# Moving the second layer's softmax normalisation from VectorE to GpSimd in the pipelined two-layer GAT and graph-convolution kernel

A Trainium2 kernel in raw Bass, reviewed for correctness before it was run.

## The reference

~~~python
import numpy as np
import jax
import jax.numpy as jnp
def _softmax(x, axis=-1):
    return jax.nn.softmax(x, axis=axis)
def _gelu(x):
    return jax.nn.gelu(x, approximate=True)
def _silu(x):
    return jax.nn.silu(x)
def _sigmoid(x):
    return jax.nn.sigmoid(x)
def _layernorm(x, axis=-1, eps=1e-05):
    m = jnp.mean(x, axis=axis, keepdims=True)
    v = jnp.var(x, axis=axis, keepdims=True)
    return (x - m) / jnp.sqrt(v + eps)
def _scatter_add(tgt, idx, src, axis=0):
    return tgt.at[idx].add(src)
def _segment_sum(src, seg, n):
    return jax.ops.segment_sum(src, seg, n)
kernel_name = 'mk_adj_preln_d2_adj_r2_21fa0e'
def setup_inputs(seed: int=0):
    np.random.seed(seed)
    _w = jnp.asarray
    def _rec_inputs():
        import jax
        import jax.numpy as jnp
        _gk = jax.random.key(seed)
        x = -1.394e-06 + 0.9999 * jax.random.normal(jax.random.fold_in(_gk, 1), (64, 128, 256), jnp.float32)
        _a = jax.random.bernoulli(jax.random.fold_in(_gk, 2), 0.015625, (64, 128, 128))
        adj = _a.astype(jnp.int32)
        return (x, adj)
    x, adj = _rec_inputs()
    def _L0_gnn_setup():
        import jax, jax.numpy as jnp
        import numpy as np
        NEG_INF = -1000000000.0
        NEG_SLOPE = 0.2
        def gat_layer(x, mask, W, a_src, a_dst, bias, concat):
            B, N, _ = x.shape
            H, F = a_src.shape
            xl = (x @ W).reshape(B, N, H, F)
            asrc = jnp.einsum('bnhf,hf->bnh', xl, a_src)
            adst = jnp.einsum('bnhf,hf->bnh', xl, a_dst)
            e = jax.nn.leaky_relu(asrc[:, :, None, :] + adst[:, None, :, :], NEG_SLOPE)
            e = jnp.where(mask[..., None], e, NEG_INF)
            attn = jax.nn.softmax(e, axis=1)
            out = jnp.einsum('bsdh,bshf->bdhf', attn, xl)
            if concat:
                out = out.reshape(B, N, H * F)
            else:
                out = out.mean(axis=2)
            return out + bias
        key = jax.random.key(seed)
        ks = jax.random.split(key, 10)
        B, N, Din, Fh, H, Dout = (8, 512, 256, 128, 4, 256)
        s = 0.05
        return {'adj': jax.random.randint(ks[0], (B, N, N), 0, 2, dtype=jnp.int32), 'x': jax.random.normal(ks[1], (B, N, Din), dtype=jnp.float32), 'W1': jax.random.normal(ks[2], (Din, H * Fh), dtype=jnp.float32) * s, 'att_src1': jax.random.normal(ks[3], (H, Fh), dtype=jnp.float32) * s, 'att_dst1': jax.random.normal(ks[4], (H, Fh), dtype=jnp.float32) * s, 'b1': jax.random.normal(ks[5], (H * Fh,), dtype=jnp.float32) * s, 'W2': jax.random.normal(ks[6], (H * Fh, Dout), dtype=jnp.float32) * s, 'att_src2': jax.random.normal(ks[7], (1, Dout), dtype=jnp.float32) * s, 'att_dst2': jax.random.normal(ks[8], (1, Dout), dtype=jnp.float32) * s, 'b2': jax.random.normal(ks[9], (Dout,), dtype=jnp.float32) * s}
    _L0_gnn_all = _L0_gnn_setup()
    _L0_gnn_in = {k: v for k, v in _L0_gnn_all.items() if k in ('W1', 'att_src1', 'att_dst1', 'b1', 'W2', 'att_src2', 'att_dst2', 'b2')}
    del _L0_gnn_all
    def _L1_gnn_setup():
        import jax, jax.numpy as jnp
        import numpy as np
        B, N, D = (32, 128, 256)
        DIR = 2
        NUM_LABELS = 16
        key = jax.random.key(seed)
        k1, k2, k3, k4 = jax.random.split(key, 4)
        feature = jax.random.normal(k1, (B, N, D), dtype=jnp.float32)
        graph = jax.random.randint(k2, (B, N, N), 0, NUM_LABELS, dtype=jnp.int64)
        weights = jax.random.normal(k3, (DIR, D, D), dtype=jnp.float32) * (1.0 / np.sqrt(D))
        stdv = 1.0 / np.sqrt(D)
        bias = jax.random.uniform(k4, (NUM_LABELS, D), dtype=jnp.float32, minval=-stdv, maxval=stdv)
        return {'feature': feature, 'graph': graph, 'weights': weights, 'bias': bias}
    _L1_gnn_all = _L1_gnn_setup()
    _L1_gnn_in = {k: v for k, v in _L1_gnn_all.items() if k in ('weights', 'bias')}
    del _L1_gnn_all
    return {'x': x, 'adj': adj, 'L0_gnn_W1': _L0_gnn_in['W1'], 'L0_gnn_att_src1': _L0_gnn_in['att_src1'], 'L0_gnn_att_dst1': _L0_gnn_in['att_dst1'], 'L0_gnn_b1': _L0_gnn_in['b1'], 'L0_gnn_W2': _L0_gnn_in['W2'], 'L0_gnn_att_src2': _L0_gnn_in['att_src2'], 'L0_gnn_att_dst2': _L0_gnn_in['att_dst2'], 'L0_gnn_b2': _L0_gnn_in['b2'], 'L1_gnn_weights': _L1_gnn_in['weights'], 'L1_gnn_bias': _L1_gnn_in['bias']}
def reference(x, adj, L0_gnn_W1, L0_gnn_att_src1, L0_gnn_att_dst1, L0_gnn_b1, L0_gnn_W2, L0_gnn_att_src2, L0_gnn_att_dst2, L0_gnn_b2, L1_gnn_weights, L1_gnn_bias):
    import jax
    import jax.numpy as jnp
    def _L0_gnn_ref(adj, x, W1, att_src1, att_dst1, b1, W2, att_src2, att_dst2, b2):
        import jax, jax.numpy as jnp
        import numpy as np
        NEG_INF = -1000000000.0
        NEG_SLOPE = 0.2
        def gat_layer(x, mask, W, a_src, a_dst, bias, concat):
            B, N, _ = x.shape
            H, F = a_src.shape
            xl = (x @ W).reshape(B, N, H, F)
            asrc = jnp.einsum('bnhf,hf->bnh', xl, a_src)
            adst = jnp.einsum('bnhf,hf->bnh', xl, a_dst)
            e = jax.nn.leaky_relu(asrc[:, :, None, :] + adst[:, None, :, :], NEG_SLOPE)
            e = jnp.where(mask[..., None], e, NEG_INF)
            attn = jax.nn.softmax(e, axis=1)
            out = jnp.einsum('bsdh,bshf->bdhf', attn, xl)
            if concat:
                out = out.reshape(B, N, H * F)
            else:
                out = out.mean(axis=2)
            return out + bias
        B, N, _ = adj.shape
        mask = (adj > 0) | jnp.eye(N, dtype=bool)[None]
        h = jax.nn.elu(gat_layer(x, mask, W1, att_src1, att_dst1, b1, concat=True))
        h = gat_layer(h, mask, W2, att_src2, att_dst2, b2, concat=False)
        return h
    def _L1_gnn_ref(feature, graph, weights, bias):
        import jax, jax.numpy as jnp
        import numpy as np
        B, N, D = (32, 128, 256)
        DIR = 2
        NUM_LABELS = 16
        out = feature + jnp.einsum('bni,doi->bno', feature, weights)
        out = out + jnp.take(bias, graph, axis=0).sum(axis=2)
        return out
    h = jnp.maximum(_layernorm(x, axis=-1), 0.0)
    x = x + _L0_gnn_ref(adj, h, L0_gnn_W1, L0_gnn_att_src1, L0_gnn_att_dst1, L0_gnn_b1, L0_gnn_W2, L0_gnn_att_src2, L0_gnn_att_dst2, L0_gnn_b2)
    h = jnp.maximum(_layernorm(x, axis=-1), 0.0)
    x = x + _L1_gnn_ref(h, adj, L1_gnn_weights, L1_gnn_bias)
    return x
_drawn_inputs = setup_inputs
def setup_inputs(seed=0):
    import zlib
    import numpy as np
    out = dict(_drawn_inputs(seed))
    spreads = {}
    factors = {'L0_gnn_att_src1': 7.131,
     'L0_gnn_att_dst1': 28.811,
     'L0_gnn_b1': 3.056,
     'L0_gnn_att_src2': 7.971,
     'L0_gnn_att_dst2': 36.413,
     'L0_gnn_b2': 2.821}
    for name, (base, spread) in spreads.items():
        noise = np.random.default_rng([zlib.crc32(name.encode()), seed]).standard_normal(out[name].shape)
        drawn = base * np.exp(spread * noise) if base else spread * noise
        out[name] = jnp.asarray(drawn.astype(out[name].dtype))
    for name, factor in factors.items():
        out[name] = (out[name] * factor).astype(out[name].dtype)
    return out
~~~

## The kernel before

This version passed the check below.

Parts that the change does not touch are left out, as marked.

~~~python
import concourse.bass as bass
from concourse import mybir
from contextlib import ExitStack
def gat_graphconv_block(
    nc: bass.Bass,
    x: bass.AP,
    adj: bass.AP,
    W1: bass.AP,
    att_src1: bass.AP,
    att_dst1: bass.AP,
    b1: bass.AP,
    W2: bass.AP,
    att_src2: bass.AP,
    att_dst2: bass.AP,
    b2: bass.AP,
    W3: bass.AP,
    label_bias: bass.AP,
    out: bass.AP,
):
    F32 = mybir.dt.float32
    F32R = mybir.dt.float32r
    BF16 = mybir.dt.bfloat16
    I32 = mybir.dt.int32
    ALU = mybir.AluOpType
    ACT = mybir.ActivationFunctionType
    AX = mybir.AxisListType
    G, N, D = x.shape
    LABELS = label_bias.shape[0]
    H, FH = att_src1.shape
    HF = H * FH
    KD = D // 128
    KH = HF // 128
    C2 = D + 2
    SLOPE = 0.2
    EXTRA = 4.0
    HUGE = 3.0e38
    EPS = 1e-5
    NEG = -float(2 ** 32)
    LO = 32
    ROWS = LO + 8
    ROWS1 = 32
    ONES = 64
    CW = 72
    TURN = 4
    AHEAD = 8
# ... lines 46 to 70 left out
    with ExitStack() as ctx:
        def sb(name, shape, dt=F32):
            return ctx.enter_context(nc.sbuf_tensor(name, shape, dt))
        def pb(name, shape):
            return ctx.enter_context(nc.psum_tensor(name, shape, F32))
        def sem(name):
            return ctx.enter_context(nc.semaphore(name))
# ... lines 78 to 158 left out
        rhs2 = two("rhs2", [128, 128], F32R)
        L2 = two("L2", [128, 128])
        nmax2 = two("nmax2", [128, 1])
        sum2 = two("sum2", [128, 1])
        rsum2 = two("rsum2", [128, 1])
        P2 = two("P2", [128, 128])
        PT2 = two("PT2", [128, 128])
        h2n = two("h2n", [128, D])
# ... lines 167 to 203 left out
        s_xl2, s_ab2hi, s_n0col, s_ab2, s_xl2sb = sem("xl2"), sem("ab2hi"), sem("n0col"), sem("ab2_done"), sem("xl2_sb")
        s_R2, s_rows2, s_z2, s_sc2, s_max2, s_exp2, s_rsum2, s_P2 = (
            sem(n) for n in ("R2", "rows2_sb", "z2", "extra2", "max2", "exp2", "rsum2_done", "P2_done"))
        s_P2T, s_PT2, s_attn2, s_x2, s_bn2, s_mv2, s_rs2a, s_rs2, s_h2n = (
            sem(n) for n in ("P2T", "PT2_sb", "attn2", "x2", "bn2_done", "mv2_done", "rs2a", "rs2", "h2n_done"))
        s_T2, s_h2hi, s_h2lo, s_fin, s_out, s_stored = (
# ... lines 210 to 213 left out
        FIX = LABELS
        STORES = 16 * (G // 2)
# ... lines 216 to 219 left out
        def copied(g, p):
            return 8 * (g - p % 2) + 16
        @block.sync
        def _(sp):
            def load(g, p):
                if p % 2:
                    return
                if after(g, 4):
                    sp.wait_ge(s_n0, g - 2)
                    sp.wait_ge(s_bn1, g - 2)
                sp.dma_start(of_graph(x_all, g, D, 2).rearrange("n (g c) -> n g c", g=2),
                             x_v[:, bass.ds(g, 2), :]).then_inc(s_x[p // 2], 16)
                sp.dma_start(of_graph(adj_all, g, N, 2).rearrange("n (g c) -> n g c", g=2),
                             adj_v[:, bass.ds(g, 2), :]).then_inc(s_adj[p // 2], 16)
            def spread_src1(g, p):
                sp.wait_ge(s_lo1, g + 1)
                sp.dma_start(rhs1[p][ONES:ONES + 3, :, :].bitcast(F32),
                             lhs1[p][LO - 2 * H:LO + H, :].bitcast(F32)).then_inc(s_src1[p % 2], 16)
            def spread_src2(g, p):
                sp.wait_ge(s_rows2, g + 1)
                sp.dma_start(rhs2[p][ONES:ONES + 2, :].bitcast(F32), lhs2[p][2:4, :].bitcast(F32)).then_inc(s_src2[p % 2], 16)
            def store(g, p):
                if p % 2 == 0:
                    return
                sp.wait_ge(s_out, g + 1)
                sp.dma_start(out_v[:, bass.ds(g - 1, 2), :],
                             of_graph(x_all, g - 1, D, 2).rearrange("n (g c) -> n g c", g=2)).then_inc(s_stored, 16)
            pipeline(sp, [(store, 8), (load, -6), (spread_src1, -1), (spread_src2, 2)])
            sp.wait_ge(s_label, 1)
            largest = sp.value_load(top_int[0:1, 0:1], min_val=0, max_val=LABELS - 1)
            sp.wait_ge(s_stored, STORES)
            with sp.If(largest > 1):
                sp.dma_start(bias_bc[:, :, :], label_bias.unsqueeze(0).broadcast_to([128, LABELS, D])).then_inc(s_biasdma, 16)
                with sp.Fori(0, G) as g:
                    sp.wait_ge(s_fixed, FIX * (g + 1))
                    sp.dma_start(out_v[:, bass.ds(g, 1), :],
                                 of_graph(x_all, g, D).rearrange("n (g c) -> n g c", g=1)).then_inc(s_restored, 16)
                sp.wait_ge(s_restored, 16 * G)
        @block.gpsimd
        def _(pool):
            pool.memset(ident[:, :], 0.0).then_inc(s_ident, 1)
            pool.memset(off_diag[:, :], NEG).then_inc(s_ident, 1)
            pool.memset(minus_half[:, :], -0.5).then_inc(s_ident, 1)
            pool.memset(eps_col[:, :], EPS).then_inc(s_ident, 1)
            pool.wait_ge(s_ident, 4)
            pool.affine_select(out=ident[:, :], in_=ident[:, :], compare_op=ALU.not_equal, fill=1.0,
                               base=0, pattern=[[-1, 128]], channel_multiplier=1).then_inc(s_ident, 1)
            pool.affine_select(out=off_diag[:, :], in_=off_diag[:, :], compare_op=ALU.not_equal, fill=0.0,
                               base=0, pattern=[[-1, 128]], channel_multiplier=1).then_inc(s_ident, 1)
            def inverse_std1(g, p):
                if p % 2:
                    return
                pool.wait_ge(s_mv1, g + 2)
                if after(g, 4):
                    pool.wait_ge(s_hn, g - 2)
                pool.tensor_tensor(ve1[:, p:p + 2], mv1[:, p:p + 2, 1], eps_col[:, :], ALU.add).then_inc(s_rs1a, 2)
                pool.wait_ge(s_rs1a, g + 2)
                pool.tensor_tensor(rstd1[:, p:p + 2], ve1[:, p:p + 2], minus_half[:, :], ALU.pow).then_inc(s_rs1, 2)
            def split_h1(g, p):
                pool.wait_ge(s_h1hi, g + 1)
                if after(g, 2):
                    pool.wait_ge(s_xl2, g - 1)
                pool.tensor_tensor(h1_lo[p][:, :, :].rearrange("p a b -> p (a b)"), h1[p][:, :],
                                   h1_hi[p][:, :, :].rearrange("p a b -> p (a b)").bitcast(F32),
                                   ALU.subtract).then_inc(s_h1lo, 1)
            def inverse_std2(g, p):
                pool.wait_ge(s_mv2, g + 1)
                if after(g, 2):
                    pool.wait_ge(s_h2n, g - 1)
                pool.tensor_tensor(ve2[p][:, :], mv2[p][:, 1:2], eps_col[:, 0:1], ALU.add).then_inc(s_rs2a, 1)
                pool.wait_ge(s_rs2a, g + 1)
                pool.tensor_tensor(rstd2[p][:, :], ve2[p][:, :], minus_half[:, 0:1], ALU.pow).then_inc(s_rs2, 1)
            def normalise1(g, p):
                pool.wait_ge(s_rsum1, g + 1)
                if after(g, 2):
                    pool.wait_ge(s_PT, g - 1)
                pool.tensor_tensor(P1[p][:, :, :], L1[p][:, :, :],
                                   rsum1[p][:, :].unsqueeze(2).broadcast_to([128, H, 128]), ALU.mult).then_inc(s_P1, 1)
            def low_h(g, p):
                pool.wait_ge(s_hThi, g + 1)
                if after(g, 2):
                    pool.wait_ge(s_xl1, g - 1)
                pool.tensor_tensor(hT_lo[p][:, :, :], hT_f[p][:, :, :], hT_hi[p][:, :, :].bitcast(F32),
                                   ALU.subtract).then_inc(s_hTlo, 1)
            def low_h2(g, p):
                pool.wait_ge(s_h2hi, g + 1)
                if after(g, 2):
                    pool.wait_ge(s_fin, g - 1)
                pool.tensor_tensor(h2T_lo[p][:, :, :], h2T_f[p][:, :, :], h2T_hi[p][:, :, :].bitcast(F32),
                                   ALU.subtract).then_inc(s_h2lo, 1)
            def mask_off_diagonal(g, p):
                if p % 2:
                    return
                pool.wait_ge(s_ident, 6)
                pool.wait_ge(s_n0, g + 2)
                pair = of_graph(mask_all, g, N, 2).rearrange("p (g d) -> p g d", g=2)
                pool.tensor_tensor(pair, pair, off_diag[:, :].unsqueeze(1).broadcast_to([128, 2, 128]),
                                   ALU.mult).then_inc(s_mask, 2)
            def add_bias2(g, p):
                if first(g):
                    pool.wait_ge(s_less, 1)
                pool.wait_ge(s_hn, g + 1)
                pool.tensor_tensor(of_graph(x_all, g, D), of_graph(x_all, g, D), b2_bc[:, :], ALU.add).then_inc(s_xb, 1)
            def low_w1(g, p):
                if not first(g):
                    return
                pool.wait_ge(s_w1hi, 1)
                pool.tensor_tensor(w1_lo[:, :, :], w1_f[:, :, :], w1_hi[:, :, :].bitcast(F32), ALU.subtract).then_inc(s_w1lo, 1)
            def low_w2(g, p):
                if not first(g):
                    return
                pool.wait_ge(s_w2hi, 1)
                pool.tensor_tensor(w2_lo[:, :, 0:D], w2_f[:, :, :], w2_hi[:, :, 0:D].bitcast(F32),
                                   ALU.subtract).then_inc(s_w2lo, 1)
            pipeline(pool, [(add_bias2, 2), (low_h, -2), (inverse_std2, 4), (inverse_std1, -3), (mask_off_diagonal, -2), (low_h2, 5),
                            (normalise1, 0), (split_h1, 1), (low_w1, -3), (low_w2, 0)])
        @block.scalar
        def _(act):
            act.dma_start(w1_f[:, :, :], W1.rearrange("(k p) n -> p k n", p=128)).then_inc(s_w1dma, 16)
            for j, a in enumerate((att_src1, att_dst1)):
                act.dma_start(rows_in[:, j, :], a.rearrange("h f -> (h f)").unsqueeze(0)).then_inc(s_rowsdma, 16)
            act.dma_start(rows_in[:, 2, :], b1.unsqueeze(0)).then_inc(s_rowsdma, 16)
            act.dma_start(w2_f[:, :, :], W2.rearrange("(k p) n -> p k n", p=128)).then_inc(s_w2dma, 16)
            for j, a in enumerate((att_src2, att_dst2)):
                act.dma_start(att2_bc[:, j, :], a.broadcast_to([128, D])).then_inc(s_w2dma, 16)
            act.dma_start(b2_bc[:, :], b2.unsqueeze(0).broadcast_to([128, D])).then_inc(s_w2dma, 16)
            for j in range(2):
                act.dma_start(w3_f[:, j, :, :], W3[j].rearrange("(k o) i -> o k i", o=128)).then_inc(s_w3dma, 16)
            act.dma_start(lab[:, :, :], label_bias[0:2, :].unsqueeze(0)).then_inc(s_labdma, 16)
            def place_label_rows(g, p):
                if not first(g):
                    return
                act.wait_ge(s_consts, 1)
                act.wait_ge(s_w3ready, 2)
                for j in range(2):
                    act.dma_start(label_rows[LO * j:LO * j + 2, :].bitcast(F32),
                                  lab_parts[:, 2 * j:2 * j + 2, :].bitcast(F32)).then_inc(s_labrow, 16)
            def no_edges(g, p):
                if p % 2 == 0:
                    act.wait_ge(s_adj[p // 2], landed(g, p))
                act.activation(of_graph(mask_all, g, N), of_graph(adj_all, g, N), ACT.Relu, bias=1.0, scale=-1.0,
                               accum_out=of_graph(n0_all, g, 1)).then_inc(s_n0, 1)
            def relu_h(g, p):
                act.wait_ge(s_T0, g + 1)
                if after(g, 2):
                    act.wait_ge(s_hTlo, g - 1)
                    act.wait_ge(s_xl1, g - 1)
                psum = pH[:, 0:D].rearrange("p (k n) -> p k n", k=KD)
                act.activation(hT_f[p][:, :, :], psum, ACT.Relu)
                act.activation(hT_hi[p][:, :, :], psum, ACT.Relu).then_inc(s_hThi, 1)
            def score_rows1(g, p):
                act.wait_ge(s_R1, g + 1)
                if after(g, 2):
                    act.wait_ge(s_z1, g - 1)
                act.activation(lhs1[p][0:ROWS1, :], pH[0:ROWS1, 0:128], ACT.Copy).then_inc(s_rows1, 1)
            def extra1(g, p):
                act.wait_ge(s_z1, g + 1)
                if after(g, 2):
                    act.wait_ge(s_P1, g - 1)
                act.activation(L1[p][:, :, :].rearrange("p h s -> p (h s)"), pZ[:, :], ACT.Relu, scale=EXTRA).then_inc(s_sc1, 1)
            def exp1(g, p):
                act.wait_ge(s_max1, g + 1)
                for h in range(H):
                    last = act.activation(L1[p][:, h, :], L1[p][:, h, :], ACT.Exp, bias=nmax1[p][:, h:h + 1], scale=-1.0,
                                          accum_out=sum1[p][:, h:h + 1])
                last.then_inc(s_exp1, 1)
            def copy_PT1(g, p):
                act.wait_ge(s_PT, g + 1)
                if after(g, 2):
                    act.wait_ge(s_attn1, g - 1)
                act.activation(PT1[p][:, :, :].rearrange("p h s -> p (h s)"), pA[:, :], ACT.Copy).then_inc(s_PT1, 1)
            def elu_exp(g, p):
                if first(g):
                    act.wait_ge(s_consts, 1)
                act.wait_ge(s_attn1, g + 1)
                if after(g, 2):
                    act.wait_ge(s_h1, g - 1)
                act.activation(elu_e[p][:, :], pA[:, :], ACT.Exp, bias=minus_one).then_inc(s_E, 1)
            def score_rows2(g, p):
                act.wait_ge(s_R2, g + 1)
                if after(g, 4):
                    act.wait_ge(s_fin, g - 3)
                act.activation(lhs2[p][0:ROWS, :], pC[p][0:ROWS, 0:128], ACT.Copy).then_inc(s_rows2, 1)
            def extra2(g, p):
                act.wait_ge(s_z2, g + 1)
                if after(g, 2):
                    act.wait_ge(s_P2, g - 1)
                act.activation(L2[p][:, :], pC[p][:, 0:128], ACT.Relu, scale=EXTRA).then_inc(s_sc2, 1)
            def exp2(g, p):
                act.wait_ge(s_max2, g + 1)
                act.activation(L2[p][:, :], L2[p][:, :], ACT.Exp, bias=nmax2[p][:, :], scale=-1.0,
                               accum_out=sum2[p][:, :]).then_inc(s_exp2, 1)
            def copy_PT2(g, p):
                act.wait_ge(s_P2T, g + 1)
                if after(g, 2):
                    act.wait_ge(s_attn2, g - 1)
                act.activation(PT2[p][:, :], pC[p][:, 0:128], ACT.Copy).then_inc(s_PT2, 1)
            def relu_h2(g, p):
                act.wait_ge(s_T2, g + 1)
                if after(g, 2):
                    act.wait_ge(s_h2lo, g - 1)
                    act.wait_ge(s_fin, g - 1)
                psum = pH[:, 0:D].rearrange("p (k n) -> p k n", k=KD)
                act.activation(h2T_f[p][:, :, :], psum, ACT.Relu)
                act.activation(h2T_hi[p][:, :, :], psum, ACT.Relu).then_inc(s_h2hi, 1)
            def high_h1(g, p):
# ... lines 426 to 453 left out
        def _(dve):
# ... lines 455 to 474 left out
            for p in range(2):
                dve.tensor_copy(rhs1[p][:, :, :], row_marks[:, 0:H].unsqueeze(2).broadcast_to([128, H, 128]))
                dve.tensor_copy(rhs2[p][:, :], row_marks[:, H:H + 1].broadcast_to([128, 128]))
                dve.tensor_copy(lhs1[p][:, :], row_marks[:, H + 2:H + 3].broadcast_to([128, 128]))
            for p in range(TURN):
                dve.tensor_copy(lhs2[p][:, :], row_marks[:, H + 1:H + 2].broadcast_to([128, 128]))
            for p in range(2):
                link(dve.memset(ab2[p][:, 0:LO + 1:LO].bitcast(F32), 1.0))
            dve.tensor_copy(ident_bf[:, 0:1], ident[:, 0:1]).then_inc(s_consts, 1)
            def weigh_w1_src(g, p):
# ... lines 485 to 488 left out
                link(dve.tensor_tensor(w1_att[:, 0, :].rearrange("p (k n) -> p k n", k=KD), w1_f[:, :, :],
                                       pA[:, :].unsqueeze(1).broadcast_to([128, KD, HF]), ALU.mult))
                dve.tensor_reduce(w1_scores[:, 0, :], w1_att[:, 0, :].rearrange("p (m f) -> p m f", f=FH), AX.X, ALU.add)
            def weigh_w1_dst(g, p):
# ... lines 493 to 495 left out
                link(dve.tensor_tensor(w1_att[:, 1, :].rearrange("p (k n) -> p k n", k=KD), w1_f[:, :, :],
                                       pZ[:, :].unsqueeze(1).broadcast_to([128, KD, HF]), ALU.mult))
                link(dve.tensor_reduce(w1_scores[:, 1, :], w1_att[:, 1, :].rearrange("p (m f) -> p m f", f=FH), AX.X, ALU.add))
                cols = w1_scores[:, :, :].rearrange("p j (k h) -> p k j h", k=KD)
# ... lines 500 to 507 left out
            def weigh_w2_src(g, p):
# ... lines 509 to 511 left out
                link(dve.tensor_tensor(w2_att[:, 0, :].rearrange("p (k n) -> p k n", k=KH), w2_f[:, :, :],
                                       att2_bc[:, 0, :].unsqueeze(1).broadcast_to([128, KH, D]), ALU.mult))
                dve.tensor_reduce(w2_scores[:, 0, :], w2_att[:, 0, :].rearrange("p (k n) -> p k n", k=KH), AX.X, ALU.add)
            def weigh_w2_dst(g, p):
                if not first(g):
                    return
                link(dve.tensor_tensor(w2_att[:, 1, :].rearrange("p (k n) -> p k n", k=KH), w2_f[:, :, :],
                                       att2_bc[:, 1, :].unsqueeze(1).broadcast_to([128, KH, D]), ALU.mult))
                link(dve.tensor_reduce(w2_scores[:, 1, :], w2_att[:, 1, :].rearrange("p (k n) -> p k n", k=KH), AX.X, ALU.add))
                scores = w2_scores[:, :, :].rearrange("p j k -> p k j")
                link(dve.tensor_copy(w2_hi[:, :, D:C2], scores))
                dve.tensor_tensor(w2_lo[:, :, D:C2], scores, w2_hi[:, :, D:C2].bitcast(F32), ALU.subtract).then_inc(s_w2ready, 1)
            def take_off_excess(g, p):
# ... lines 525 to 528 left out
                for j in range(2):
                    dve.tensor_copy(rhs2[j][0:1, :], pY[0:1, D:D + 1].broadcast_to([1, 128]))
                link(dve.tensor_tensor(b2_bc[:, :], b2_bc[:, :], pY[:, 0:D], ALU.add))
                for j in range(2):
                    last = dve.tensor_tensor(rhs2[j][LO:LO + 1, :], pY[LO:LO + 1, D:D + 1].broadcast_to([1, 128]),
                                             excess_high[LO:LO + 1, :].bitcast(F32).broadcast_to([1, 128]), ALU.subtract)
                last.then_inc(s_less, 1)
            def sum_w3(g, p):
# ... lines 537 to 544 left out
            def label_terms(g, p):
# ... lines 546 to 548 left out
                dve.tensor_tensor(lab_f[:, 1, :], lab[:, 0, :], lab[:, 1, :], ALU.subtract)
                link(dve.tensor_scalar(lab_f[:, 0, :], lab[:, 1, :], float(N), None, ALU.mult))
                link(dve.tensor_copy(lab_parts[:, 0:2, :], lab_f[:, :, :]))
                dve.tensor_tensor(lab_parts[:, 2:4, :], lab_f[:, :, :], lab_parts[:, 0:2, :].bitcast(F32),
# ... lines 553 to 560 left out
            def stats1(g, p):
# ... lines 562 to 566 left out
                dve.bn_stats(bn1[:, p, :], of_graph(x_all, g, D)).then_inc(s_bn1, 1)
            def release1(g, p):
                if p % 2 == 0:
                    return
                if after(g, 5):
                    dve.wait_ge(s_hn, g - 3)
                dve.wait_ge(s_bn1, g + 1)
            def release2(g, p):
                if after(g, 2):
                    dve.wait_ge(s_h2n, g - 1)
            def aggregate1(g, p):
                if p % 2 == 0:
                    return
                dve.wait_ge(s_ident, 6)
                dve.wait_ge(s_bn1, g + 1)
                dve.bn_aggr(mv1[:, p - 1, :], bn1[:, p - 1, :])
                dve.bn_aggr(mv1[:, p, :], bn1[:, p, :]).then_inc(s_mv1, 2)
            def largest_labels(g, p):
                if p % 2 == 0:
                    return
                dve.wait_ge(s_n0, g + 1)
                dve.tensor_reduce(of_graph(top_label, (g - 1) // 2, 1), of_graph(adj_all, g - 1, N, 2),
                                  AX.X, ALU.max).then_inc(s_top, 1)
            def largest_of_rows(g, p):
                if not isinstance(g, int) or g != G - 1:
                    return
                dve.wait_ge(s_top, G // 2)
                dve.tensor_reduce(top[:, :], top_label[:, :], AX.X, ALU.max).then_inc(s_top, 1)
            def largest_label(g, p):
                if not isinstance(g, int) or g != G - 1:
                    return
                dve.wait_ge(s_toprow, 1)
                link(dve.tensor_reduce(top_row[:, :], pX[0:1, 0:128], AX.X, ALU.max))
                dve.tensor_copy(top_int[:, :], top_row[:, :]).then_inc(s_label, 1)
            def layer_norm1(g, p):
                dve.wait_ge(s_rs1, g + 1)
                if after(g, 2):
                    dve.wait_ge(s_T0, g - 1)
                dve.tensor_scalar(hn[p][:, :], of_graph(x_all, g, D), mv1[:, p, 0:1], rstd1[:, p:p + 1],
                                  ALU.subtract, ALU.mult).then_inc(s_hn, 1)
            def layer_norm2(g, p):
                dve.wait_ge(s_rs2, g + 1)
                if after(g, 2):
                    dve.wait_ge(s_T2, g - 1)
                dve.tensor_scalar(h2n[p][:, :], of_graph(x_all, g, D), mv2[p][:, 0:1], rstd2[p][:, :],
                                  ALU.subtract, ALU.mult).then_inc(s_h2n, 1)
            def low_rows1(g, p):
                dve.wait_ge(s_rows1, g + 1)
                dve.tensor_tensor(lhs1[p][LO:LO + ROWS1, :], pH[0:ROWS1, 0:128], lhs1[p][0:ROWS1, :].bitcast(F32),
                                  ALU.subtract).then_inc(s_lo1, 1)
            def features1(g, p):
                dve.wait_ge(s_xl1, g + 1)
                if after(g, 2):
                    dve.wait_ge(s_attn1, g - 1)
                if first(g):
                    dve.wait_ge(s_b1, 1)
                dve.tensor_tensor(xl[p][:, :], pX[:, :], b1_bc[:, :], ALU.add).then_inc(s_xlsb, 1)
            def leaky1(g, p):
                dve.wait_ge(s_ident, 6)
                dve.wait_ge(s_sc1, g + 1)
                for h in range(H):
                    last = dve.tensor_tensor_reduce(L1[p][:, h, :], pZ[:, h * 128:(h + 1) * 128], L1[p][:, h, :], -SLOPE, HUGE,
                                                    ALU.add, ALU.min, nmax1[p][:, h:h + 1])
                last.then_inc(s_max1, 1)
            def recip1(g, p):
                dve.wait_ge(s_exp1, g + 1)
                dve.reciprocal(rsum1[p][:, :], sum1[p][:, :]).then_inc(s_rsum1, 1)
            def elu_max(g, p):
                dve.wait_ge(s_E, g + 1)
                if after(g, 2):
                    dve.wait_ge(s_h1lo, g - 1)
                dve.scalar_tensor_tensor(h1[p][:, :], elu_e[p][:, :], 1.0, pA[:, :], ALU.min, ALU.max).then_inc(s_h1, 1)
            def high_scores2(g, p):
                dve.wait_ge(s_xl2, g + 1)
                if after(g, 2):
                    dve.wait_ge(s_R2, g - 1)
                dve.tensor_copy(ab2[p][:, 2:LO + 3:LO], pY[:, D:C2]).then_inc(s_ab2hi, 1)
            def zero_counts(g, p):
                dve.wait_ge(s_n0, g + 1)
                if after(g, 2):
                    dve.wait_ge(s_R2, g - 1)
                dve.tensor_copy(ab2[p][:, 1:LO + 2:LO], of_graph(n0_all, g, 1).broadcast_to([128, 2])).then_inc(s_n0col, 1)
            def low_scores2(g, p):
                dve.wait_ge(s_ab2hi, g + 1)
                dve.tensor_tensor(ab2[p][:, 3:LO + 4:LO], pY[:, D:C2], ab2[p][:, 2:LO + 3:LO].bitcast(F32),
                                  ALU.subtract).then_inc(s_ab2, 1)
            def leaky2(g, p):
                dve.wait_ge(s_ident, 6)
                dve.wait_ge(s_sc2, g + 1)
                dve.tensor_tensor_reduce(L2[p][:, :], pC[p][:, 0:128], L2[p][:, :], -SLOPE, HUGE,
                                         ALU.add, ALU.min, nmax2[p][:, :]).then_inc(s_max2, 1)
            def recip2(g, p):
                dve.wait_ge(s_exp2, g + 1)
                dve.reciprocal(rsum2[p][:, :], sum2[p][:, :]).then_inc(s_rsum2, 1)
            def normalise2(g, p):
                dve.wait_ge(s_rsum2, g + 1)
                if after(g, 2):
                    dve.wait_ge(s_P2T, g - 1)
                dve.tensor_scalar(P2[p][:, :], L2[p][:, :], rsum2[p][:, :], None, ALU.mult).then_inc(s_P2, 1)
            def residual1(g, p):
                dve.wait_ge(s_attn2, g + 1)
                dve.wait_ge(s_xb, g + 1)
                dve.tensor_tensor(of_graph(x_all, g, D), pC[p][:, 0:D], of_graph(x_all, g, D), ALU.add).then_inc(s_x2, 1)
            def stats2(g, p):
                dve.wait_ge(s_ident, 6)
                dve.wait_ge(s_x2, g + 1)
                dve.bn_stats(bn2[p][:, :], of_graph(x_all, g, D)).then_inc(s_bn2, 1)
            def aggregate2(g, p):
                dve.wait_ge(s_ident, 6)
                dve.wait_ge(s_bn2, g + 1)
                dve.bn_aggr(mv2[p][:, :], bn2[p][:, :]).then_inc(s_mv2, 1)
            def residual2(g, p):
                dve.wait_ge(s_fin, g + 1)
                dve.wait_ge(s_h2n, g + 1)
                dve.tensor_tensor(of_graph(x_all, g, D), pF[:, 0:D], of_graph(x_all, g, D), ALU.add).then_inc(s_out, 1)
            pipeline(dve, [(weigh_w2_dst, 0), (high_scores2, 3), (zero_counts, 3), (take_off_excess, 2), (low_scores2, 3),
                           (weigh_w1_src, -2), (features1, 1), (layer_norm2, 5), (sum_w3, 1), (recip2, 4), (recip1, 1),
                           (elu_max, 2), (normalise2, 4), (low_rows1, -1), (release1, -4), (layer_norm1, -2), (leaky1, 0),
                           (aggregate1, -4), (residual2, 7), (residual1, 4), (weigh_w1_dst, -2),
                           (largest_labels, 3), (split_w3, 3), (weigh_w2_src, -2), (stats2, 4), (release2, 4),
                           (label_terms, 2), (stats1, -5), (aggregate2, 4), (leaky2, 3), (largest_of_rows, 3),
                           (largest_label, 6)])
            dve.wait_ge(s_label, 1)
            labelled = dve.value_load(top_int[0:1, 0:1], min_val=0, max_val=LABELS - 1)
            with dve.If(labelled > 1):
                for j in range(LABELS - 2):
                    link(dve.memset(label_no[:, j:j + 1], float(j + 2)))
                dve.wait_ge(s_biasdma, 16)
                dve.tensor_tensor(bias_bc[:, 2:, :], bias_bc[:, 2:, :],
                                  bias_bc[:, 1:2, :].broadcast_to([128, LABELS - 2, D]), ALU.subtract).then_inc(s_diff, 1)
                dve.wait_ge(s_diff, 1)
                with dve.Fori(0, G) as g:
                    dve.tensor_tensor(is_label[:, :, :], of_graph(adj_all, g, N).unsqueeze(1).broadcast_to([128, LABELS - 2, N]),
                                      label_no[:, :].unsqueeze(2).broadcast_to([128, LABELS - 2, N]),
                                      ALU.is_equal).then_inc(s_fixed, 1)
                    dve.wait_ge(s_fixed, FIX * g + 1)
                    dve.tensor_reduce(label_count[:, :], is_label[:, :, :], AX.X, ALU.add).then_inc(s_fixed, 1)
                    for j in range(LABELS - 2):
                        dve.wait_ge(s_fixed, FIX * g + 2 + j)
                        dve.scalar_tensor_tensor(of_graph(x_all, g, D), bias_bc[:, j + 2, :], label_count[:, j:j + 1],
                                                 of_graph(x_all, g, D), ALU.mult, ALU.add).then_inc(s_fixed, 1)
        @block.tensor
        def _(pe):
            pe.wait_ge(s_one, 1)
            pe.wait_ge(s_rowsdma, 48)
            for j, spread in enumerate((pA, pZ, pY)):
                pe.matmul(spread[:, :], one_row[:, :], rows_in[:, j, :], start=True, stop=True).then_inc(s_spread, 1)
            pe.wait_ge(s_consts, 2)
            def transpose_w3(g, p):
                if not first(g):
                    return
                pe.wait_ge(s_w3ready, 1)
                for ki in range(KD):
                    for ko in range(KD):
                        mm = pe.transpose(pF[:, ki * D + ko * 128:ki * D + (ko + 1) * 128],
                                          w3_f[:, 0, ko, ki * 128:(ki + 1) * 128], ident[:, :])
                mm.then_inc(s_w3T, 1)
            def sum_w2(g, p):
                if not first(g):
                    return
                pe.wait_ge(s_w2ready, 1)
                pe.wait_ge(s_b1, 1)
                for k in range(KH):
                    pe.matmul(pY[:, 0:D], minus_ones[:, :], w2_f[:, k, :], start=(k == 0), stop=(k == KH - 1))
                for k in range(2 * KH):
                    mm = pe.matmul(pY[:, D:D + 1], minus_ones[:, :], w2_scores[:, k // KH, k % KH:k % KH + 1],
                                   start=(k == 0), stop=(k == 2 * KH - 1))
                mm.then_inc(s_w2sum, 1)
            def transpose_h(g, p):
                pe.wait_ge(s_hn, g + 1)
                if after(g, 7):
                    pe.wait_ge(s_h2hi, g - 6)
                elif g:
                    pe.wait_ge(s_lo1, g)
                for k in range(KD):
                    mm = pe.transpose(pH[:, k * 128:(k + 1) * 128], hn[p][:, k * 128:(k + 1) * 128], ident[:, :])
                mm.then_inc(s_T0, 1)
            def score_terms1(g, p):
                if first(g):
                    pe.wait_ge(s_w1ready, 1)
                pe.wait_ge(s_hTlo, g + 1)
                for k in range(KD):
                    pe.matmul(pH[0:CW, 0:128], w1_att_cols[:, k, 0, :], hT_hi[p][:, k, :], start=(k == 0), stop=False)
                    mm = pe.matmul(pH[0:CW, 0:128], w1_att_cols[:, k, 1, :], hT_lo[p][:, k, :], start=False, stop=(k == KD - 1))
                mm.then_inc(s_R1, 1)
            def project1(g, p):
                if first(g):
                    pe.wait_ge(s_w1lo, 1)
                pe.wait_ge(s_hTlo, g + 1)
                if after(g, 1):
                    pe.wait_ge(s_xlsb, g)
                for k in range(KD):
                    pe.matmul(pX[:, :], hT_hi[p][:, k, :], w1_hi[:, k, :], start=(k == 0), stop=False)
                    pe.matmul(pX[:, :], hT_hi[p][:, k, :], w1_lo[:, k, :], start=False, stop=False)
                    mm = pe.matmul(pX[:, :], hT_lo[p][:, k, :], w1_hi[:, k, :], start=False, stop=(k == KD - 1))
                mm.then_inc(s_xl1, 1)
            def scores1(g, p):
                pe.wait_ge(s_mask, g + 1)
                if after(g, 1):
                    pe.wait_ge(s_max1, g)
                pe.matmul(pZ[:, :].rearrange("p (h s) -> p h s", h=H), of_graph(mask_all, g, N),
                          ident_bf[:, :].unsqueeze(1).broadcast_to([128, H, 128]), start=True, stop=False)
                pe.wait_ge(s_src1[p % 2], copied(g, p))
                pe.matmul(pZ[:, :], lhs1[p][:, :], rhs1[p][:, :, :].rearrange("p h s -> p (h s)"),
                          start=False, stop=True).then_inc(s_z1, 1)
            def transpose_P1(g, p):
                pe.wait_ge(s_P1, g + 1)
                if after(g, 1):
# ... lines 775 to 808 left out
            def transpose_P2(g, p):
                pe.wait_ge(s_P2, g + 1)
                pe.transpose(pC[p][:, 0:128], P2[p][:, :], ident[:, :]).then_inc(s_P2T, 1)
            def attend2(g, p):
                pe.wait_ge(s_PT2, g + 1)
# ... lines 814 to 844 left out
_INS = ["x", "adj", "L0_gnn_W1", "L0_gnn_att_src1", "L0_gnn_att_dst1", "L0_gnn_b1", "L0_gnn_W2", "L0_gnn_att_src2",
        "L0_gnn_att_dst2", "L0_gnn_b2", "L1_gnn_weights", "L1_gnn_bias"]
def kernel(**inputs):
# ... lines 848 to 852 left out
    for name in _INS:
        a = np.ascontiguousarray(inputs[name])
        arrays[f"in_{name}"] = a
        args.append(nc.dram_tensor(f"in_{name}", a.shape, mybir.dt.from_np(a.dtype), kind="ExternalInput").ap())
    args.append(nc.dram_tensor("out", inputs["x"].shape, mybir.dt.float32, kind="ExternalOutput").ap())
# ... lines 858 to 861 left out
~~~

## The change

The second attention layer multiplies its exponentials `L2` by the reciprocal row sums `rsum2` to give `P2`, which TensorE then transposes. The change takes this step off VectorE, which has the longest list of stages, and gives it to GpSimd, where the first layer's `normalise1` already runs. The reciprocal stays on VectorE, and the stage keeps its semaphores and its pipeline offset of 4. The per-partition scalar multiply becomes a `tensor_tensor` with a broadcast `[128, 1]` operand.

~~~diff
--- before.py
+++ after.py
@@ -306,8 +306,14 @@
                 if after(g, 2):
                     pool.wait_ge(s_fin, g - 1)
                 pool.tensor_tensor(h2T_lo[p][:, :, :], h2T_f[p][:, :, :], h2T_hi[p][:, :, :].bitcast(F32),
                                    ALU.subtract).then_inc(s_h2lo, 1)
+            def normalise2(g, p):
+                pool.wait_ge(s_rsum2, g + 1)
+                if after(g, 2):
+                    pool.wait_ge(s_P2T, g - 1)
+                pool.tensor_tensor(P2[p][:, :], L2[p][:, :], rsum2[p][:, :].broadcast_to([128, 128]),
+                                   ALU.mult).then_inc(s_P2, 1)
             def mask_off_diagonal(g, p):
                 if p % 2:
                     return
                 pool.wait_ge(s_ident, 6)
@@ -331,9 +337,9 @@
                 pool.wait_ge(s_w2hi, 1)
                 pool.tensor_tensor(w2_lo[:, :, 0:D], w2_f[:, :, :], w2_hi[:, :, 0:D].bitcast(F32),
                                    ALU.subtract).then_inc(s_w2lo, 1)
             pipeline(pool, [(add_bias2, 2), (low_h, -2), (inverse_std2, 4), (inverse_std1, -3), (mask_off_diagonal, -2), (low_h2, 5),
-                            (normalise1, 0), (split_h1, 1), (low_w1, -3), (low_w2, 0)])
+                            (normalise2, 4), (normalise1, 0), (split_h1, 1), (low_w1, -3), (low_w2, 0)])
         @block.scalar
         def _(act):
             act.dma_start(w1_f[:, :, :], W1.rearrange("(k p) n -> p k n", p=128)).then_inc(s_w1dma, 16)
             for j, a in enumerate((att_src1, att_dst1)):
@@ -657,13 +663,8 @@
                                          ALU.add, ALU.min, nmax2[p][:, :]).then_inc(s_max2, 1)
             def recip2(g, p):
                 dve.wait_ge(s_exp2, g + 1)
                 dve.reciprocal(rsum2[p][:, :], sum2[p][:, :]).then_inc(s_rsum2, 1)
-            def normalise2(g, p):
-                dve.wait_ge(s_rsum2, g + 1)
-                if after(g, 2):
-                    dve.wait_ge(s_P2T, g - 1)
-                dve.tensor_scalar(P2[p][:, :], L2[p][:, :], rsum2[p][:, :], None, ALU.mult).then_inc(s_P2, 1)
             def residual1(g, p):
                 dve.wait_ge(s_attn2, g + 1)
                 dve.wait_ge(s_xb, g + 1)
                 dve.tensor_tensor(of_graph(x_all, g, D), pC[p][:, 0:D], of_graph(x_all, g, D), ALU.add).then_inc(s_x2, 1)
@@ -680,9 +681,9 @@
                 dve.wait_ge(s_h2n, g + 1)
                 dve.tensor_tensor(of_graph(x_all, g, D), pF[:, 0:D], of_graph(x_all, g, D), ALU.add).then_inc(s_out, 1)
             pipeline(dve, [(weigh_w2_dst, 0), (high_scores2, 3), (zero_counts, 3), (take_off_excess, 2), (low_scores2, 3),
                            (weigh_w1_src, -2), (features1, 1), (layer_norm2, 5), (sum_w3, 1), (recip2, 4), (recip1, 1),
-                           (elu_max, 2), (normalise2, 4), (low_rows1, -1), (release1, -4), (layer_norm1, -2), (leaky1, 0),
+                           (elu_max, 2), (low_rows1, -1), (release1, -4), (layer_norm1, -2), (leaky1, 0),
                            (aggregate1, -4), (residual2, 7), (residual1, 4), (weigh_w1_dst, -2),
                            (largest_labels, 3), (split_w3, 3), (weigh_w2_src, -2), (stats2, 4), (release2, 4),
                            (label_terms, 2), (stats1, -5), (aggregate2, 4), (leaky2, 3), (largest_of_rows, 3),
                            (largest_label, 6)])
~~~

## The check

The check is the build for the chip, then a run in the instruction-level simulator with its race detector on. The run must end, and the outputs must be finite and agree with the reference within bounds. The ways it can end:

A. it passes
B. a data race: two accesses to the same memory (SBUF, PSUM or DRAM) that nothing orders, a PSUM bank conflict among them
C. a semaphore race: a wait that different increments can meet, or an increment or clear that is not ordered with a wait and can change what the wait sees
D. deadlock or hang: instructions wait on each other for ever, whether the build finds the cycle, the simulator stops, or the run times out
E. NaN or inf turns up in an output or on the way
F. wrong values: finite, but they differ from the reference by more than the check allows
G. a read of memory that was never written or still holds another tile's data, or an access out of bounds
H. the build refuses the kernel: no space, an operand or instruction that the hardware rules do not allow, or a check of the builder such as low-precision accumulation
I. the chip stops the program with an error

## The review, before the run

**Operands.** `L2[p]`, `P2[p]` and the broadcast `rsum2[p]` are all SBUF float32 of `[128, 128]` after broadcasting. GpSimd touches no PSUM here. `normalise1` already uses the same kind of broadcast multiply on this engine. The product is unchanged, so the numerics are safe.

**RAW on `L2` and `rsum2`.** ScalarE's `exp2` writes `L2` and `sum2` and raises `s_exp2`. VectorE's `recip2` waits for that and raises `s_rsum2`. GpSimd waits `pool.wait_ge(s_rsum2, g + 1)`, so both inputs are ordered.

**WAR on `L2` and `rsum2`.** `extra2(g+2)` waits `act.wait_ge(s_P2, g - 1)` in its own numbering, which means `normalise2(g)` has completed. `recip2(g+2)` follows it through `s_sc2`, `s_max2` and `s_exp2`. The WAR on `rsum2` is therefore ordered by a semaphore chain.

**WAR on `P2`.** `pool.wait_ge(s_P2T, g - 1)` holds the write until the transpose of graph g-2 has read the buffer.

**Counts.** `s_P2` still rises by one per graph and now has GpSimd as its only producer. No clear or threshold changes.

**Program order on GpSimd.** This place deserves the least trust. Each engine runs one in-order stream. The helper `pipeline` is not shown, but the old VectorE list fixes its meaning. There `recip2`, `normalise2`, `residual1`, `stats2` and `aggregate2` all have offset 4, appear in dependency order and worked. Stages of equal offset therefore handle the same graph in one turn, in list order. The signs fit too: `load` is at -6 and `store` at 8, so g is the turn minus the offset.

The new GpSimd list has `(inverse_std2, 4)` third and `(normalise2, 4)` seventh. In turn 4 both handle g = 0, with `inverse_std2(0)` first. Its first line is `pool.wait_ge(s_mv2, g + 1)`, so it needs `s_mv2 >= 1`. Tracing that backwards for g = 0:

- `s_mv2` comes from `aggregate2(0)`, which waits `s_bn2 >= 1`.
- `s_bn2` comes from `stats2(0)`, which waits `s_x2 >= 1`.
- `s_x2` comes from `residual1(0)`, which waits `dve.wait_ge(s_attn2, g + 1)`.
- `s_attn2` comes from `attend2(0)`, which waits `pe.wait_ge(s_PT2, g + 1)`.
- `s_PT2` comes from `copy_PT2(0)`, which waits `act.wait_ge(s_P2T, g + 1)`.
- `s_P2T` comes from `transpose_P2(0)`, which waits `pe.wait_ge(s_P2, g + 1)`.
- `s_P2` comes only from `normalise2(0)`, four entries behind the blocked wait in the same GpSimd turn.

That is a closed cycle. No earlier turn breaks it, because offset 4 first yields g = 0 in turn 4. The semaphores start at zero, so no spare count lets the first wait through.

Before the change, GpSimd could sit in `inverse_std2(0)` while VectorE ran `recip2(0)`, `normalise2(0)` and the rest of the chain. Now VectorE can finish `recip2(0)` but stops at `residual1(0)`. TensorE stops at `transpose_P2(0)`, and ScalarE and the loads then run dry. The Trainium skill's "Debugging Trainium Hangs" lists an unsatisfiable set of semaphore waits as a cause of kernel-level hangs, and this is one.

The stage would have to precede `inverse_std2` in the GpSimd list, with the surrounding waits traced again. Alternatively, `inverse_std2` could move to a later offset, with `layer_norm2` checked against it.

**Could something fail sooner?** The new instruction has legal operands, and its accesses are ordered as shown above. No out-of-bounds or unwritten read was found. The remaining doubt is the hidden helper, but any stable ordering that keeps the old VectorE list working also keeps `inverse_std2(g)` ahead of `normalise2(g)`.

Chances: A 0.03, B 0.02, C 0.01, D 0.91, E 0.005, F 0.005, G 0.005, H 0.01, I 0.005.

Forecast: D.

## The result

The version deadlocked.

~~~text
DeadlockException: Deadlock detected!
simulate(): machine quiescent with 9 timeline(s) still parked — deadlock:
  core 0 I-1085: parked on SemWait { wait: SyncWait { sync_type: semaphore, id: 173, ant_name: Some("P2T"), wait_mode: sem_ge_imm, wait_value: Some(1), wait_reg: None }, receive_overhead_ns: 8 }
  core 0 I-1087: parked on DeviceAcquire { device: Engine { engine: Activation, component: WAIT_STAGE }, role: OTHER, parts: DeviceParts { mask: 65535, mode: 0 } }
  core 0 I-1089: parked on DeviceAcquire { device: Engine { engine: Activation, component: WAIT_STAGE }, role: OTHER, parts: DeviceParts { mask: 65535, mode: 0 } }
  core 0 I-2367: parked on SemWait { wait: SyncWait { sync_type: semaphore, id: 175, ant_name: Some("attn2"), wait_mode: sem_ge_imm, wait_value: Some(1), wait_reg: None }, receive_overhead_ns: 11 }
  core 0 I-4047: parked on DeviceAcquire { device: Engine { engine: PE, component: WAIT_STAGE }, role: OTHER, parts: DeviceParts { mask: 65535, mode: 0 } }
  core 0 I-4047: parked on SemWait { wait: SyncWait { sync_type: semaphore, id: 172, ant_name: Some("P2_done"), wait_mode: sem_ge_imm, wait_value: Some(1), wait_reg: None }, receive_overhead_ns: 29 }
  core 0 I-4049: parked on DeviceAcquire { device: Engine { engine: PE, component: WAIT_STAGE }, role: OTHER, parts: DeviceParts { mask: 65535, mode: 0 } }
  core 0 I-429: parked on SemWait { wait: SyncWait { sync_type: semaphore, id: 139, ant_name: Some("hThi"), wait_mode: sem_ge_imm, wait_value: Some(7), wait_reg: None }, receive_overhead_ns: 8 }
  core 0 I-89: parked on SemWait { wait: SyncWait { sync_type: semaphore, id: 166, ant_name: Some("rows2_sb"), wait_mode: sem_ge_imm, wait_value: Some(3), wait_reg: None }, receive_overhead_ns: 0 }
  Core 0: PE waits for PL, PL waits for ACT, ACT waits for PE.
  The program has branches, so an instruction said to be still to come may never run.
  Core 0: PE is stuck at I-4047 (Matmult, kernel.py:812): P2_done (Sem172) is 0 and must be >= 1. PL I-439 (TensorTensor, kernel.py:314) would add 1, but comes 6 instructions after I-429, where PL is stuck; 19 more instructions would add to it.
  Core 0: PL is stuck at I-429 (EventSemaphore, just before kernel.py:302): hThi (Sem139) is 6 and must be >= 7. ACT I-1095 (Activation, kernel.py:375) would add 1, but comes 6 instructions after I-1085, where ACT is stuck; 17 more instructions would add to it.
  Core 0: ACT is stuck at I-1085 (Activation, kernel.py:422): P2T (Sem173) is 0 and must be >= 1. PE I-4047 (Matmult, kernel.py:812) would add 1, but PE is stuck at it; 19 more instructions would add to it.
[cut]
~~~

## The repair

A later version passed the same check. Against the failing version:

~~~diff
--- before.py
+++ after.py
@@ -332,19 +332,19 @@
                 pool.wait_ge(s_w1hi, 1)
                 pool.tensor_tensor(w1_lo[:, :, :], w1_f[:, :, :], w1_hi[:, :, :].bitcast(F32), ALU.subtract).then_inc(s_w1lo, 1)
             def low_w2(g, p):
                 if not first(g):
                     return
                 pool.wait_ge(s_w2hi, 1)
                 pool.tensor_tensor(w2_lo[:, :, 0:D], w2_f[:, :, :], w2_hi[:, :, 0:D].bitcast(F32),
                                    ALU.subtract).then_inc(s_w2lo, 1)
             pipeline(pool, [(add_bias2, 2), (low_h, -2), (inverse_std2, 4), (inverse_std1, -3), (mask_off_diagonal, -2), (low_h2, 5),
-                            (normalise2, 4), (normalise1, 0), (split_h1, 1), (low_w1, -3), (low_w2, 0)])
+                            (normalise2, 3), (normalise1, 0), (split_h1, 1), (low_w1, -3), (low_w2, 0)])
         @block.scalar
         def _(act):
             act.dma_start(w1_f[:, :, :], W1.rearrange("(k p) n -> p k n", p=128)).then_inc(s_w1dma, 16)
             for j, a in enumerate((att_src1, att_dst1)):
                 act.dma_start(rows_in[:, j, :], a.rearrange("h f -> (h f)").unsqueeze(0)).then_inc(s_rowsdma, 16)
             act.dma_start(rows_in[:, 2, :], b1.unsqueeze(0)).then_inc(s_rowsdma, 16)
             act.dma_start(w2_f[:, :, :], W2.rearrange("(k p) n -> p k n", p=128)).then_inc(s_w2dma, 16)
             for j, a in enumerate((att_src2, att_dst2)):
                 act.dma_start(att2_bc[:, j, :], a.broadcast_to([128, D])).then_inc(s_w2dma, 16)
~~~

## Why

**The fault.** The change put `normalise2` into the GpSimd list as `(normalise2, 4)`, behind `(low_h, -2)` and `(inverse_std2, 4)`. GpSimd is one in-order stream, so every wait listed ahead in a turn must be met first. The helper `pipeline` is left out, but the message fits g = turn minus offset. GpSimd is stuck on `hThi` >= 7, and `low_h` waits `pool.wait_ge(s_hThi, g + 1)`, so this is `low_h` for g = 6 and turn 4. Turn 4 is also where offset 4 first gives `normalise2` g = 0.

**Code order on each engine.**

- GpSimd: `low_h(6)` stands five list entries ahead of `normalise2(0)` in turn 4. Counting from the hunk header, kernel.py:302 is the `hT_lo` subtraction and 314 is the new multiply. The tool puts I-439 six instructions after I-429.
- ScalarE: `copy_PT2(0)` (I-1085, kernel.py:422) comes first. The activation that would raise `hThi` (I-1095, kernel.py:375, in `relu_h`) comes six instructions later. The ScalarE list is left out, so this order rests on the tool.
- TensorE: `transpose_P2(0)` (I-4047, kernel.py:812) both waits for `P2_done` and raises `P2T`.

**Who waits for whom.** TensorE needs `P2_done` >= 1, which only `normalise2(0)` can supply first. GpSimd cannot reach it before `low_h(6)` gets `hThi` = 7, and `hThi` is 6. ScalarE cannot reach the seventh `relu_h` before `copy_PT2(0)` gets `P2T` >= 1. That increment is on the transpose TensorE is stuck at. This is the tool's "PE waits for PL, PL waits for ACT, ACT waits for PE."

The parked wait on `attn2` >= 1 fits VectorE at `residual1(0)`. The wait on `rows2_sb` >= 3 fits `spread_src2(2)` on the sync engine. Both are consequences.

Before the change VectorE ran `normalise2(0)`, so GpSimd could wait in `low_h(6)` while the second layer of graph 0 moved on.

**A second cycle behind the first.** The code also closes a loop through `inverse_std2(0)`, which waits for `s_mv2` >= 1. That needs `aggregate2(0)`, `stats2(0)`, `residual1(0)` and, through `attend2(0)`, `normalise2(0)`. It stands ahead of `normalise2(0)` in the same turn. The run never got that far, so this cycle alone is not run.

**The repair.** One token changes: `(normalise2, 4)` becomes `(normalise2, 3)`. Graph 0 is then normalised in turn 3, ahead of all of turn 4, including `low_h(6)` and `inverse_std2(0)`. In general `normalise2(g)` now runs before `low_h(g + 6)` and `inverse_std2(g)`, so both cycles are cut. This is a cure: no wait was dropped, and the same operands and semaphores remain. GpSimd now waits for `recip2(g)`, which VectorE lists at offset 4. The passing run shows that this wait is met.

The multiply, its broadcast operand and its semaphore counts were not at fault, since the repair leaves them as they are; the waits on `P2_done` and `P2T` are links of the cycle, but the stage's place in the stream closed it.

**Not settled.** The bodies of `pipeline` and the ScalarE list are not visible. The effect of the new offset on speed is not shown.

## On a chip

The same hang would be expected on a chip, because each engine's stream meets the same waits in the same order and none of the waits in the cycle can be satisfied. The Trainium skill's "Debugging Trainium Hangs" gives unsatisfiable semaphore waits as a cause of kernel hangs, which end in an execution timeout. No chip run is shown.

## The review in hindsight

The letter was right, and the deciding step was placing the new stage in GpSimd's own turn and asking what an entry ahead of it needs: "In turn 4 both handle g = 0, with `inverse_std2(0)` first." The cycle it traced follows from the code, and its prediction that VectorE stops at `residual1(0)` and TensorE at `transpose_P2(0)` fits the parked waits.

The real flaw is that it traced only the entry of equal offset. The run stopped one entry earlier, at `low_h(6)`. The two fixes it offered suffer for that, though for the first it asked that the surrounding waits be traced again, which would have met `low_h`. Moving `inverse_std2` to a later offset leaves `low_h(6)` ahead of `normalise2(0)`, and so does putting `normalise2` just before `inverse_std2` in the list. By the tool's cycle both would still deadlock (not run).

The order of `copy_PT2(0)` and the seventh `relu_h` on ScalarE lies in left-out lines, so the full cycle could not be read. The visible list still showed `(low_h, -2)` ahead of `normalise2`, with a wait on ScalarE's `s_hThi` for a graph six further on.

## What to carry to other kernels

When a stage moves to another engine in a software pipeline with in-order streams, list every wait ahead of it in the new engine's turn, including those for other graphs at other offsets. For each one, ask whether its producer engine must first pass something that depends on the moved stage. Keeping the old offset is not enough: here offset 4 worked on VectorE, deadlocked on GpSimd, and offset 3 passed. Before accepting a fix, check that it clears every such wait and not only the first cycle found.
